# A change to a kernel

A Trainium2 kernel in raw Bass. Each change is traced through the code before it is run; then its result is given, and at the end why.

## The inputs

The reference program's inputs, by name, type and shape:

~~~text
L0_attn_hidden_states: float32 [8, 512, 128]
L0_attn_norm_w: float32 [128]
L0_attn_in_proj_w: float32 [128, 5152]
L0_attn_conv_w: float32 [3072, 4]
L0_attn_conv_b: float32 [3072]
L0_attn_dt_bias: float32 [32]
L0_attn_A_log: float32 [32]
L0_attn_D: float32 [32]
L0_attn_gate_norm_w: float32 [2048]
L0_attn_out_proj_w: float32 [2048, 128]
L0_ffn_ln1_g: float32 [128]
L0_ffn_ln1_b: float32 [128]
L0_ffn_w1: float32 [512, 128]
L0_ffn_b1: float32 [512]
L0_ffn_ln2_g: float32 [512]
L0_ffn_ln2_b: float32 [512]
L0_ffn_w2: float32 [128, 512]
L0_ffn_b2: float32 [128]
~~~

## The kernel

This version passes the check below. Parts that the changes do not touch are left out, as marked.

~~~python
from contextlib import ExitStack
import numpy as np
import concourse.bass as bass
from concourse import mybir
F32 = mybir.dt.float32
F32R = mybir.dt.float32r
BF16 = mybir.dt.bfloat16
ALU = mybir.AluOpType
ACT = mybir.ActivationFunctionType
AX_X = mybir.AxisListType.X
P = 128
NB, S, DM = 8, 512, 128
H, HP, G, NS, KW = 32, 64, 8, 64, 4
DI = H * HP
CH = S // P
NCH = NB * CH
UNITS, R = G // 2, 4
SLOTS = UNITS * R
TILES = 10
CONVS = 6
HID = 512
HT = HID // P
EPS = 1e-5
MAGIC = 1.5 * 2.0 ** 23
Z0, X0, B0, C0, DT0 = 0, DI, 2 * DI, 2 * DI + G * NS, 2 * DI + 2 * G * NS
DPROJ = DT0 + H
PLAN = [[2], [3, 4], [0, 1], [5]]
CONV_ORDER = [(q, t) for q in range(UNITS) for r in range(R) for t in PLAN[r]]
NCONV = len(CONV_ORDER)
def tap_numbers():
    found, n = {}, 0
    for q in range(UNITS):
        for r in range(R):
            for shift in range(1, KW):
                for t in PLAN[r]:
                    found[q, t, shift] = n
                    n += 1
    return found
TAP = tap_numbers()
NTAP = len(TAP)
LAG_SSD, LAG_M, LAG_STATE, LAG_Y, LAG_SUM, LAG_VAR, LAG_FACTOR, LAG_NORM, LAG_OUT = 4, 5, 6, 7, 8, 12, 13, 14, 15
NXW = 2 * (CH - 1)
SUM_SLOTS, QUANT_SLOTS, QUANT_END = (5, 6), (6, 7), 12
EARLY_STEPS = {12: -2, 13: -1, 14: 0}
XN_SLOT = 7
XO_SLOT = LAG_OUT
def back(b, n, lag):
    m = n - lag
    while m < 0:
        b, m = b - 1, m + SLOTS
    if isinstance(b, int) and not 0 <= b < NB:
        return None
    return b, m
def following(b):
    return None if isinstance(b, int) and b + 1 >= NB else b + 1
def misc_plan():
    plan = []
    for q in range(UNITS):
        for r in range(R):
            n = 4 * q + r
            plan.append((n, "xt", LAG_SSD, 0))
            plan.append((n, "s", LAG_STATE, 0))
            if r == 0:
                plan.append((n, "var", LAG_VAR, 0))
                plan += [(n, "cb", LAG_SSD, 0), (n, "cb", LAG_SSD, 1)]
            if r == 1:
                plan.append((n, "bt", LAG_M, 0))
# ... lines 68 to 73 left out
MISC = misc_plan()
DT_STEPS = 16
ROOT_STEPS = (2, 10)
EARLY_ROWS = {1: (1, 2), 2: (3, 4), 3: (5, 6, 7)}
PROJ = [(4 * q + r, t) for q in range(UNITS) for r in range(R) for t in PLAN[r] + ["z"]]
assert len(PROJ) % 2 == 0
FIRST_BANKS = (0, 4, 1, 5, 6, 7)
assert len(MISC) % 2 == 0
def log1p_series(degree=9):
    fit = np.polynomial.chebyshev.Chebyshev.interpolate(lambda x: np.log1p(0.5 + 0.5 * x) / (0.5 + 0.5 * x), degree)
    return [float(c) * 2.0 ** k for k, c in enumerate(np.polynomial.chebyshev.cheb2poly(fit.coef))]
def build(nc, hid_in, norm_w, in_w, conv_w, conv_b, dt_bias, a_log, d_skip, gnorm_w, out_w,
          ln1_g, ln1_b, w1, b1, ln2_g, ln2_b, w2, b2, out):
    ctx = ExitStack()
    with ctx:
        def sb(name, shape, dt=F32):
            return ctx.enter_context(nc.sbuf_tensor(name, shape, dt))
        def pb(name, shape, dt=F32):
            return ctx.enter_context(nc.psum_tensor(name, shape, dt))
        def sem(name):
            return ctx.enter_context(nc.semaphore(name))
# ... lines 95 to 116 left out
        dt_all = sb("dt_all", [P, NCH, H])
        spread = sb("spread", [P, R, 3, S])
        da_dram = nc.dram_tensor("decay_scratch", (H, NB * S), F32, kind="Internal").ap()
        pr_dram = nc.dram_tensor("product_scratch", (H, NB * S), F32, kind="Internal").ap()
        xn_dram = nc.dram_tensor("xn_scratch", (P, NCH, DM), F32, kind="Internal").ap()
        res_dram = nc.dram_tensor("residual_scratch", (P, NCH, DM), F32, kind="Internal").ap()
        x1_dram = nc.dram_tensor("x1_scratch", (P, NCH, DM), F32, kind="Internal").ap()
# ... lines 124 to 134 left out
        cdec = sb("cdec", [P, 4, S])
        pend = sb("pend", [P, 4, CH])
        xw = sb("xw", [P, 2, CH - 1, P])
        hpk = sb("hpk", [P, 2, CH - 1, NS])
# ... lines 139 to 146 left out
        def xn_of(ring, b):
            return ring[:, bass.ds(b % 2, 1), :].rearrange("p a s -> p (a s)")
        def chan_of(q, t):
            return 0 if t == 0 else 1 + (CONVS - 1) * (q % 2) + t - 1
        bank = [pb(f"bank{i}", [P, S]) for i in range(8)]
        proj_bank, ident_bank, misc_bank, y_bank, out_bank = bank[0:2], bank[3], bank[4:6], (bank[6], bank[2]), bank[7]
        def tile_bank(b, n, t):
            if isinstance(b, int) and b == 0 and n < R and t != "z":
                return bank[FIRST_BANKS[CONV_ORDER.index((0, t))]]
            return proj_bank[PROJ.index((n, t)) % 2]
# ... lines 157 to 205 left out
        rows_stored = [sem("rows_stored_even"), sem("rows_stored_odd")]
        spread_loaded = [sem(f"spread_loaded_{i}") for i in range(R)]
        wo_scaled = sem("wo_scaled")
        proj_ready = sem("proj_ready")
# ... lines 210 to 229 left out
        scanned = sem("scanned")
        cdec_done = sem("cdec_done")
        pend_done = sem("pend_done")
        m_done = sem("m_done")
        s_ready = sem("s_ready")
        hstep = sem("hstep")
        y_ready = sem("y_ready")
        skipped = sem("skipped")
        gated_done = sem("gated_done")
# ... lines 239 to 283 left out
        def after(eng, s, per, b, i):
            if isinstance(b, int) and b * per + i + 1 <= 0:
                return
            eng.wait_ge(s, b * per + (i + 1))
        def xdt_there(eng, b, m):
            after(eng, xdt_done, 2 * CH * SLOTS, b, 2 * CH * (m + 1) - 1)
        def raw_t(i):
            return work[:, 1024 * i:1024 * i + 1024].rearrange("p (c d) -> p c d", d=DM)
# ... lines 292 to 311 left out
        def ffn_steps(step, loop):
            step(1, 1, 0)
            with loop(1, NB // 2 - 1) as k:
                step(k * 2, 0, k)
                step(k * 2 + 1, 1, k)
            for i in range(NB - 2, NB + 2):
                step(i, i % 2, i // 2)
        def early(step, b, n):
            if b == NB and n in EARLY_STEPS:
                i = EARLY_STEPS[n]
                step(i, i % 2, i // 2)
        def there(i, shift):
            return not isinstance(i, int) or 0 <= i + shift < NB
        def reach(eng, s, value, per, more=0):
            if isinstance(value, int) and value * per + more <= 0:
                return
            eng.wait_ge(s, value * per + more)
        def tile_sources(q):
            found = []
            bsrc = raw_w2[:, P * q:P * q + P]
            csrc = raw_w2[:, G * NS + P * q:G * NS + P * q + P]
            found.append((0, (bsrc, lambda w: w[:, q, 0, :])))
            found.append((1, (csrc, lambda w: w[:, q, 1, :])))
            for t0, at in ((2, X0), (CONVS, Z0)):
                src = raw_w[:, at + 512 * q:at + 512 * q + 512].rearrange("p (a r d) -> p r a d", a=2, r=R)
                found.append((t0, (src, lambda w, t0=t0: w[:, q, t0:t0 + R, :].rearrange("p r (a d) -> p r a d", a=2))))
            return found
        NSMALL = 2 + 2 * UNITS * 4 + 4 + 4
        def misc_position(kind, n, k=0):
            return [j for j, x in enumerate(MISC) if x[0] == n and x[1] == kind][k]
        def misc_of(kind, n, k=0):
            return misc_bank[misc_position(kind, n, k) % 2][:, :]
        block = ctx.enter_context(nc.Block())
        @block.sync
        def _(sp):
            x_v = hid_in.rearrange("b (c p) d -> p (b c) d", p=P)
            for i in range(4):
                sp.dma_start(xg[i], x_v[:, 8 * i:8 * i + 8, :]).then_inc(x_loaded[i], 16)
            with nc.allow_non_contiguous_dma(reason="small parameters"):
                sp.dma_start(nw[:, :], norm_w.rearrange("(p o) -> p o", o=1)).then_inc(w2_loaded, 16)
            sp.dma_start(raw_w2, in_w[:, 4096:DPROJ]).then_inc(w2_loaded, 16)
            sp.dma_start(raw_w, in_w[:, 0:4096]).then_inc(w_loaded, 16)
            with nc.allow_non_contiguous_dma(reason="small parameters"):
                sp.dma_start(dtb[:, :], dt_bias.rearrange("(o h) -> o h", o=1).broadcast_to([P, H])).then_inc(small_loaded, 16)
                sp.dma_start(alog[:, :], a_log.rearrange("(o h) -> o h", o=1).broadcast_to([P, H])).then_inc(small_loaded, 16)
                for a in range(2):
                    half = slice(HP * a, HP * a + HP)
                    for q in range(UNITS):
                        sp.dma_start(cw[half, q, 2:CONVS, :],
                                     conv_w[0:DI].rearrange("(q a r p) k -> q a p r k", q=UNITS, a=2, r=R)[q, a]).then_inc(small_loaded, 16)
                        sp.dma_start(cb_bias[half, q, 2:CONVS],
                                     conv_b[0:DI].rearrange("(q a r p) -> q a p r", q=UNITS, a=2, r=R)[q, a]).then_inc(small_loaded, 16)
                        sp.dma_start(gnw[half, R * q:R * q + R],
                                     gnorm_w.rearrange("(q a r p) -> q a p r", q=UNITS, a=2, r=R)[q, a]).then_inc(small_loaded, 16)
                        sp.dma_start(dskip[half, R * q:R * q + R],
                                     d_skip.rearrange("(q a r) -> q a r", q=UNITS, a=2)[q, a:a + 1].broadcast_to([HP, R])).then_inc(small_loaded, 16)
                for t, at in ((0, DI), (1, DI + G * NS)):
                    sp.dma_start(cw[:, :, t, :], conv_w[at:at + G * NS].rearrange("(q p) k -> p q k", p=P)).then_inc(small_loaded, 16)
                    sp.dma_start(cb_bias[:, :, t], conv_b[at:at + G * NS].rearrange("(q p) -> p q", p=P)).then_inc(small_loaded, 16)
                sp.dma_start(fg1[:, :], ln1_g.rearrange("(p o) -> p o", o=1)).then_inc(small_loaded, 16)
                sp.dma_start(fb1[:, :], ln1_b.rearrange("(p o) -> p o", o=1)).then_inc(small_loaded, 16)
                sp.dma_start(fg2[:, :], ln2_g.rearrange("(t p) -> p t", p=P)).then_inc(small_loaded, 16)
                sp.dma_start(fb2[:, :], ln2_b.rearrange("(t p) -> p t", p=P)).then_inc(small_loaded, 16)
            for a in range(2):
                src = out_w.rearrange("(q a r p) d -> a p q r d", q=UNITS, a=2, r=R)[a]
                for q in range(UNITS):
                    sp.dma_start(w_out[HP * a:HP * a + HP, R * q:R * q + R, :], src[:, q]).then_inc(wo_loaded, 16)
            for i in range(4):
                sp.wait_ge(xn_done, i + 1)
                sp.dma_start(xn_dram[:, 8 * i:8 * i + 8, :], raw_t(i)).then_inc(xn_stored, 16)
            for i in range(4):
                sp.wait_ge(resid, i + 1)
                sp.dma_start(res_dram[:, 8 * i:8 * i + 8, :], xg[i]).then_inc(res_stored, 16)
            sp.wait_ge(res_stored, 64)
            sp.wait_ge(xn_stored, 64)
            def store_rows(i):
                sp.wait_ge(rows_ready, i + 1)
                sp.dma_start(da_dram[:, S * i:S * i + S], da_stage[i % 2]).then_inc(rows_stored[i % 2], 16)
                sp.dma_start(pr_dram[:, S * i:S * i + S], pr_stage[i % 2]).then_inc(rows_stored[i % 2], 16)
            def spread_rows(b, m):
                q, r = divmod(m, R)
                tok = bass.ds(b * S, S)
                after(sp, cdec_done, SLOTS, b, m - R)
                after(sp, pend_done, SLOTS, b, m - R)
                head = 8 * q + r
                sp.dma_start(spread[:, r, 0:2, :], da_dram[head:head + 5:4, tok].unsqueeze(0).broadcast_to([P, 2, S])).then_inc(spread_loaded[r], 16)
                for a in range(2):
                    sp.dma_start(spread[HP * a:HP * a + HP, r, 2, :],
                                 pr_dram[head + 4 * a:head + 4 * a + 1, tok].broadcast_to([HP, S])).then_inc(spread_loaded[r], 16)
            def residual_turn(b):
                if not (isinstance(b, int) and b < 2):
                    sp.wait_ge(x1_done, b - 1)
                    sp.dma_start(x1_dram[:, bass.ds((b - 2) * CH, CH), :], r_stage[:, :, :]).then_inc(x1_stored, 16)
                    sp.wait_ge(x1_stored, (b - 1) * 16)
                sp.dma_start(r_stage[:, :, :], res_dram[:, bass.ds((b - 1) * CH, CH), :]).then_inc(res_loaded, 16)
            def slot(b, n):
                if n == 0 and following(b) is not None:
                    sp.wait_ge(xnt_ready, b + 1)
                    sp.dma_start(xn_stage[:, :, :], xn_dram[:, bass.ds((b + 1) * CH, CH), :]).then_inc(staged, 16)
                if n == 2 and not (isinstance(b, int) and b == 0):
                    residual_turn(b)
                spread_rows(b, n)
            store_rows(0)
            sp.wait_ge(rows_stored[0], 32)
            for n in range(R):
                slot(0, n)
            for i in range(1, NB):
                store_rows(i)
            for k in range(2):
                sp.wait_ge(rows_stored[k], 32 * NB // 2)
            for n in range(R, SLOTS):
                slot(0, n)
            for n in range(SLOTS):
                slot(1, n)
            with sp.Fori(2, NB - 1) as b:
                for n in range(SLOTS):
                    slot(b, n)
            for n in range(SLOTS):
                slot(NB - 1, n)
            residual_turn(NB)
            sp.wait_ge(silu_done, NB * NCONV)
            sp.dma_start(qw[:, 0, :].rearrange("p (t d) -> p t d", d=DM), w1.rearrange("(t p) d -> p t d", p=P)).then_inc(q_load, 16)
            sp.dma_start(qw[:, 1, :], w2).then_inc(q_load, 16)
            def load(i, par):
                reach(sp, f_xn, i, CH, CH)
                sp.dma_start(fx[:, par, :, :], x1_dram[:, bass.ds((i + 2) * CH, CH), :]).then_inc(f_loaded[par], 16)
            def step(i, par, k):
                if there(i, 2) and not (isinstance(i, int) and i <= 1):
                    load(i, par)
            sp.wait_ge(m_done, NB * SLOTS)
            sp.wait_ge(y_ready, NB * SLOTS)
            for i in range(-2, 0):
                load(i, i % 2)
            sp.dma_start(bias1[:, :], b1.rearrange("(o h) -> o h", o=1).broadcast_to([P, HID])).then_inc(b1_load, 16)
            sp.dma_start(bias2[:, :], b2.rearrange("(o h) -> o h", o=1).broadcast_to([P, DM])).then_inc(b_load, 16)
            for i in range(0, 2):
                load(i, i % 2)
            sp.wait_ge(x1_done, NB)
            sp.dma_start(x1_dram[:, (NB - 1) * CH:NB * CH, :], r_stage[:, :, :]).then_inc(x1_stored, 16)
            sp.wait_ge(x1_stored, 16 * NB)
            sp.dma_start(fres, x1_dram).then_inc(b_load, 16)
            ffn_steps(step, sp.Fori)
            sp.wait_ge(f_stored, 16 * NB)
        @block.gpsimd
        def _(gp):
            gp.memset(ident4[:, :], 0.0).then_inc(consts, 1)
            gp.memset(neghalf[:, :], -0.5).then_inc(consts, 1)
            gp.memset(eps_c[:, :], EPS).then_inc(consts, 1)
            gp.memset(zeros, 0.0).then_inc(consts, 1)
            gp.memset(blockones[:, :], 0.0).then_inc(consts, 1)
            gp.wait_ge(consts, 5)
# ... lines 463 to 478 left out
            def slot(b, n):
# ... lines 480 to 487 left out
                if back(b, n, LAG_NORM) is not None:
# ... lines 489 to 492 left out
                    gp.tensor_tensor(gated[:, v % 2, m % R, :], gated[:, v % 2, m % R, :], rbs[:, :], ALU.mult).then_inc(normed, 1)
                if back(b, n, LAG_SSD) is not None:
                    bb, m = back(b, n, LAG_SSD)
                    if m % R == 0:
                        after(gp, silu_done, NCONV, bb, CONV_ORDER.index((m // R, 1)))
                    after(gp, spread_loaded[m % R], 48 * UNITS, bb, 48 * (m // R) + 47)
                    after(gp, y_ready, SLOTS, bb, m - R)
                    gp.tensor_tensor(cdec[:, m % R, :], spread[:, m % R, 2, :], chan[:, chan_of(m // R, 1), :], ALU.mult).then_inc(cdec_done, 1)
                ssd = back(b, n, LAG_M)
                if ssd is not None:
                    bb, m = ssd
                    mq, mr = divmod(m, R)
                    after(gp, cb_copied, 2 * UNITS, bb, 2 * mq + 1)
# ... lines 506 to 518 left out
            def step(i, par, k):
# ... lines 520 to 529 left out
                    reach(gp, f_nrm, i, CH, -CH)
                    gp.tensor_tensor(r_h, ve_h, neghalf[:, 0:CH], ALU.pow).then_inc(f_hr, 1)
                if there(i, -1):
                    if isinstance(i, int) and i == 1:
                        gp.wait_ge(b_load, 32)
                    rest = fres[:, bass.ds((i - 1) * CH, CH), :]
                    gp.tensor_tensor(rest, rest, bias2[:, :].unsqueeze(1).broadcast_to([P, CH, DM]), ALU.add).then_inc(f_xb, 1)
            for n in range(SLOTS):
                slot(0, n)
            with gp.Fori(1, NB - 1) as b:
                for n in range(SLOTS):
                    slot(b, n)
            for b in (NB - 1, NB):
                for n in range(SLOTS):
                    slot(b, n)
                    early(step, b, n)
            gp.wait_ge(xo_ready, NB)
            ffn_steps(step, gp.Fori)
        @block.scalar
        def _(act):
            for i in range(4):
                act.wait_ge(cent, i + 1)
                act.activation(raw_t(i), xc[i], ACT.Square).then_inc(sqd, 1)
            for k in range(2):
                act.wait_ge(rstep_v, ROOT_STEPS[k])
                act.activation(root, var_eps, ACT.Sqrt).then_inc(rstep_a, 1)
            for b in range(NB):
                if b == 1:
                    act.wait_ge(w2_loaded, 32)
                    act.activation(raw_w2, raw_w2, ACT.Copy, scale=nw[:, :]).then_inc(w_norm, 1)
                act.wait_ge(xn_t, b + 1)
                if b >= 2:
                    act.wait_ge(dt_mm, b - 1)
                act.activation(xn_cm[b % 2][:, :], bank[b % 2][:, :], ACT.Copy).then_inc(xn_copied, 1)
            act.wait_ge(xnt_ready, 1)
            act.activation(xn_hi[:, 0, :], bank[6][:, :], ACT.Copy).then_inc(hi_done, 1)
            act.wait_ge(dt_raw, 2)
            act.activation(wk[1], wk[0], ACT.Abs).then_inc(raw_parts, 1)
            act.wait_ge(raw_parts, 1)
            act.activation(wk[1], wk[1], ACT.Exp, scale=-1.0).then_inc(dtstep_a, 1)
            act.wait_ge(dt_aux, 2)
            act.activation(aexp[:, :, :], aexp[:, :, :], ACT.Exp).then_inc(dtstep_a, 1)
            act.wait_ge(w_loaded, 16)
            act.activation(raw_w, raw_w, ACT.Copy, scale=nw[:, :]).then_inc(w_norm, 1)
            act.wait_ge(w_norm, 2)
            for q in range(UNITS):
                for t0, src in tile_sources(q):
                    act.activation(src[1](w_hi), src[0], ACT.Copy).then_inc(whi, 1)
            act.wait_ge(wo_loaded, 16 * 2 * UNITS)
            act.wait_ge(small_loaded, NSMALL * 16)
            for k in range(SLOTS):
                act.activation(w_out[:, k, :], w_out[:, k, :], ACT.Copy, scale=gnw[:, k:k + 1]).then_inc(wo_scaled, 1)
            act.wait_ge(dtstep_v, DT_STEPS)
            act.activation(wk[4], wk[4], ACT.Exp, scale=-1.0).then_inc(dtstep_a, 1)
            act.wait_ge(dtstep_a, 3)
            act.wait_ge(xn_stored, 64)
            def rows(i):
                act.wait_ge(da_t, i + 1)
                if i >= 2:
                    act.wait_ge(rows_stored[i % 2], 32 * (i // 2))
                act.activation(da_stage[i % 2], bank[2][0:H, :], ACT.Copy).then_inc(da_copied, 1)
            rows(0)
            act.wait_ge(res_stored, 64)
            def slot(b, n):
                q, r = divmod(n, R)
                real = not (isinstance(b, int) and b == NB)
                weigh = back(b, n, LAG_M)
                if weigh is not None:
                    bb, m = weigh
                    mr = m % R
                    after(act, scanned, 2 * SLOTS, bb, 2 * m + 1)
                    xdt_there(act, bb, m)
                    after(act, s_ready, SLOTS, bb, m - 2)
                    for c in range(CH - 1):
                        for a in range(2):
                            half = slice(HP * a, HP * a + HP)
                            act.activation(xw[:, mr % 2, c, half], xdt[:, mr, P * c + HP * a:P * c + HP * a + HP], ACT.Copy,
                                           scale=lm[:, mr, a, P * c + P - 1:P * c + P]).then_inc(xw_done, 1)
                if real:
                    for t in PLAN[r]:
                        ci = CONV_ORDER.index((q, t))
                        after(act, proj_ready, NCONV, b, ci)
                        after(act, silu_done, NCONV, b, ci - 4)
                        act.activation(conv[:, ci % 4, :], tile_bank(b, n, t)[:, :], ACT.Identity,
                                       scale=cw[:, q, t, KW - 1:KW], bias=cb_bias[:, q, t:t + 1]).then_inc(acc_init, 1)
                prev = back(b, n, 1)
                if prev is not None:
                    bb, m = prev
                    pq, prr = divmod(m, R)
                    for t in PLAN[prr]:
                        i = CONV_ORDER.index((pq, t))
                        after(act, tap, NTAP, bb, TAP[pq, t, KW - 1])
                        if t == 0:
                            after(act, bt_ready, UNITS, bb, pq - 1)
                            after(act, cb_ready, 2 * UNITS, bb, 2 * (pq - 1) + 1)
                        elif t == 1:
                            after(act, cdec_done, SLOTS, bb, 4 * (pq - 2) + 3)
                        else:
                            after(act, skipped, SLOTS, bb, 4 * (pq - 2) + t - 2)
                        act.activation(chan[:, chan_of(pq, t), :], conv[:, i % 4, :], ACT.Silu).then_inc(silu_done, 1)
                ssd = back(b, n, LAG_SSD)
                if isinstance(b, int) and (b, n) == (0, LAG_SUM):
                    for k in range(2):
                        act.wait_ge(rows_stored[k], 32 * NB // 2)
                if ssd is not None:
                    bb, m = ssd
                    after(act, xt_ready, SLOTS, bb, m)
                    after(act, y_ready, SLOTS, bb, m - 4)
                    for c in range(CH):
                        for a in range(2):
                            at = P * c + HP * a
                            head = 8 * (m // R) + 4 * a + r
                            dt_h = dt_all[:, bass.ds(bb * CH + c, 1), head:head + 1].rearrange("p c h -> p (c h)")
                            act.activation(xdt[:, r, at:at + HP], misc_of("xt", n)[:, at:at + HP], ACT.Copy, scale=dt_h).then_inc(xdt_done, 1)
                yy = back(b, n, LAG_SUM)
                if yy is not None:
                    bb, m = yy
                    after(act, gated_done, SLOTS, bb, m)
                    v = m // R
                    if m % R == 0:
                        after(act, var_ready, UNITS, bb, v - 2)
                        after(act, ssum_step, 3 * UNITS, bb, 3 * v - 1)
                        dst = ssum[:, v % 2, :]
                    else:
                        after(act, ssum_step, 3 * UNITS, bb, 3 * v + m % R - 2)
                        dst = sq[:, :]
                    act.activation(dst, gated[:, v % 2, m % R, :], ACT.Square).then_inc(sq_done, 1)
                if r == 1 and back(b, n, LAG_FACTOR) is not None:
                    bb, m = back(b, n, LAG_FACTOR)
                    v = m // R
                    after(act, rstd_done, UNITS, bb, v)
                    after(act, rbc_ready, UNITS, bb, v - 1)
                    act.activation(rexp[:, :, :], rtok[:, :].unsqueeze(2).broadcast_to([P, 2 * CH, HP]), ACT.Copy).then_inc(rexp_done, 1)
                if n == XN_SLOT and following(b) is not None:
                    after(act, xnt_ready, 1, b, 1)
                    act.activation(xn_of(xn_hi, following(b)), misc_of("xn", n), ACT.Copy).then_inc(hi_done, 1)
                if n == XO_SLOT - 1 and back(b, n, SLOTS) is not None:
                    bb, _ = back(b, n, SLOTS)
                    after(act, out_step, SLOTS, bb, SLOTS - 1)
                    after(act, xo_ready, 1, bb, -1)
                    act.activation(ocm[:, :], out_bank[:, :], ACT.Copy).then_inc(out_copied, 1)
                if r == 0 and back(b, n, LAG_VAR) is not None:
                    bb, m = back(b, n, LAG_VAR)
# ... lines 673 to 677 left out
                if r == 1 and back(b, n, LAG_M) is not None:
# ... lines 679 to 681 left out
                    after(act, s_ready, SLOTS, bb, m - 1)
                    act.activation(bt[:, :, :], misc_of("bt", n).rearrange("p (c d) -> p c d", c=CH), ACT.Copy).then_inc(bt_copied, 1)
                if ssd is not None:
                    bb, m = ssd
                    after(act, z_ready, SLOTS, bb, m)
                    after(act, gated_done, SLOTS, bb, m - 4)
                    act.activation(gate[:, m % R, :], tile_bank(b, n, "z")[:, :], ACT.Silu).then_inc(gate_done, 1)
                if r == 0 and ssd is not None:
                    bb, m = ssd
                    v = m // R
                    for a in range(2):
                        after(act, cb_ready, 2 * UNITS, bb, 2 * v + a)
                        after(act, m_done, SLOTS, bb, m - 1)
                        act.activation(cbs[:, a, :], misc_of("cb", n, a), ACT.Copy).then_inc(cb_copied, 1)
                if r == 1 and back(b, n, LAG_FACTOR) is not None:
                    bb, m = back(b, n, LAG_FACTOR)
                    v = m // R
                    after(act, rbc_ready, UNITS, bb, v)
                    after(act, normed, SLOTS, bb, 4 * v - 1)
                    act.activation(rbs[:, :], misc_of("rbc", n), ACT.Copy).then_inc(rbc_copied, 1)
            def step(i, par, k):
                if there(i, 0):
# ... lines 704 to 728 left out
            for b in (NB - 1, NB):
                for n in range(SLOTS):
# ... lines 731 to 735 left out
                    if (b, n) == (NB, QUANT_END):
                        for k in range(2):
                            act.wait_ge(q_t, k + 1)
                            act.activation((w1t, w2t)[k][:, :], bank[2 + k][:, :], ACT.Copy).then_inc(q_copied, 1)
                    early(step, b, n)
            act.wait_ge(xo_ready, NB)
# ... lines 742 to 744 left out
        def _(dve):
            V = nc.vector
            for i in range(4):
# ... lines 748 to 752 left out
                V.tensor_tensor(xc[i], xg[i],
                                stat[:, 32 + 8 * i:40 + 8 * i].unsqueeze(2).broadcast_to([P, 8, DM]),
                                ALU.subtract).then_inc(cent, 1)
            for i in range(4):
# ... lines 757 to 760 left out
            def rchain(ins):
                nonlocal step
                step += 1
                ins.then_inc(rstep_v, 1)
                dve.wait_ge(rstep_v, step)
# ... lines 766 to 781 left out
            def scaled(out, i, factor):
                return V.tensor_tensor(out, xc[i], factor[:, 8 * i:8 * i + 8].unsqueeze(2).broadcast_to([P, 8, DM]), ALU.mult)
            for i in range(4):
                scaled(raw_t(i), i, r12).then_inc(xn_done, 1)
# ... lines 786 to 793 left out
            def chain(ins):
                nonlocal step
                step += 1
                ins.then_inc(dtstep_v, 1)
                dve.wait_ge(dtstep_v, step)
            dve.wait_ge(dt_mm, NB)
            raw3 = wk[0].rearrange("p (c h) -> p c h", h=H)
            for k in range(2):
                V.tensor_tensor(raw3[:, 16 * k:16 * k + 16, :], bank[2 + k][:, :].rearrange("p (c h) -> p c h", h=H),
                                dtb[:, :].unsqueeze(1).broadcast_to([P, 16, H]), ALU.add).then_inc(dt_raw, 1)
            dve.wait_ge(hi_done, 1)
            V.tensor_tensor(xn_lo[:, 0, :], bank[6][:, :], xn_hi[:, 0, :].bitcast(F32), ALU.subtract).then_inc(lo_done, 1)
            dve.wait_ge(raw_parts, 1)
            chain(V.tensor_scalar(wk[0], wk[0], 0.0, None, ALU.max))
            series = log1p_series()
            dve.wait_ge(dtstep_a, 1)
            chain(V.tensor_scalar(wk[2], wk[1], -0.5, None, ALU.add))
            chain(V.tensor_scalar(wk[3], wk[2], series[-1], None, ALU.mult))
            for c in series[-2:0:-1]:
                chain(V.scalar_tensor_tensor(out=wk[3], in0=wk[3], scalar=c, in1=wk[2], op0=ALU.add, op1=ALU.mult))
            chain(V.scalar_tensor_tensor(out=wk[3], in0=wk[3], scalar=series[0], in1=wk[1], op0=ALU.add, op1=ALU.mult))
            chain(V.tensor_tensor(dt_all[:, :, :].rearrange("p c h -> p (c h)"), wk[3], wk[0], ALU.add))
            dve.wait_ge(dtstep_a, 2)
            dve.wait_ge(resid, 4)
            w4 = wk[4].rearrange("p (c h) -> p c h", h=H)
            chain(V.tensor_tensor(w4, dt_all[:, :, :], aexp[:, 0:1, :].broadcast_to([P, NCH, H]), ALU.mult))
            chain(V.tensor_scalar(wk[4], wk[4], 200.0, None, ALU.min))
            chain(V.tensor_tensor(w4, w4, aexp[:, 1:2, :].broadcast_to([P, NCH, H]), ALU.mult))
            assert step == DT_STEPS, step
            def rows(i):
                dve.wait_ge(da_copied, i + 1)
                if i >= 2:
                    dve.wait_ge(rows_stored[i % 2], 32 * (i // 2))
                for c in range(CH):
                    tok = slice(P * c, P * c + P)
                    V.tensor_tensor_scan(pr_stage[i % 2][:, tok], da_stage[i % 2][:, tok], zeros[:, :], 1.0,
                                         ALU.mult, ALU.add).then_inc(pr_scan, 1)
                dve.wait_ge(pr_scan, CH * (i + 1))
                V.memset(da_stage[i % 2].rearrange("p (c i) -> p c i", c=CH)[:, :, 0:1], 0.0).then_inc(rows_ready, 1)
            rows(0)
            dve.wait_ge(res_stored, 64)
            dve.wait_ge(xn_stored, 64)
            def slot(b, n):
                q, r = divmod(n, R)
                real = not (isinstance(b, int) and b == NB)
                ssd, state, yy = back(b, n, LAG_SSD), back(b, n, LAG_STATE), back(b, n, LAG_Y)
                def scans():
                    bb, m = ssd
                    after(dve, y_ready, SLOTS, bb, m - 4)
                    if isinstance(bb, int) and (bb, m) == (0, 0):
                        dve.wait_ge(wlo, 4 * UNITS)
                        dve.wait_ge(ident_ready, 1)
                    after(dve, spread_loaded[m % R], 48 * UNITS, bb, 48 * (m // R) + 47)
                    for a in range(2):
                        V.tensor_tensor_scan(lm[:, m % R, a, :], spread[:, m % R, a, :], ident_bank[:, :], 0.0,
                                             ALU.mult, ALU.add).then_inc(scanned, 1)
                def taps(shift):
                    for t in PLAN[r]:
                        ci = CONV_ORDER.index((q, t))
                        if shift == 1:
                            after(dve, acc_init, NCONV, b, ci)
                        else:
                            after(dve, tap, NTAP, b, TAP[q, t, shift - 1])
                        V.scalar_tensor_tensor(out=conv[:, ci % 4, shift:S], in0=tile_bank(b, n, t)[:, 0:S - shift],
                                               scalar=cw[:, q, t, KW - 1 - shift:KW - shift],
                                               in1=conv[:, ci % 4, shift:S], op0=ALU.mult, op1=ALU.add).then_inc(tap, 1)
                def state_step(c):
                    bb, m = state
                    sbank = misc_of("s", n)
                    if c == 0:
                        after(dve, s_ready, SLOTS, bb, m)
                        after(dve, y_ready, SLOTS, bb, m - 2)
                        V.tensor_copy(hpk[:, m % 2, 0, :], sbank[:, 0:NS]).then_inc(hstep, 1)
                    else:
                        after(dve, hstep, 3 * SLOTS, bb, 3 * m + c - 1)
                        V.scalar_tensor_tensor(out=hpk[:, m % 2, c, :], in0=hpk[:, m % 2, c - 1, :],
                                               scalar=pend[:, m % R, c:c + 1], in1=sbank[:, NS * c:NS * c + NS],
                                               op0=ALU.mult, op1=ALU.add).then_inc(hstep, 1)
                def chunk_products():
                    bb, m = ssd
                    V.tensor_copy(pend[:, m % R, :].unsqueeze(2),
                                  spread[:, m % R, 2, :].rearrange("p (c i) -> p c i", c=CH)[:, :, P - 1:P]).then_inc(pend_done, 1)
                def skip():
                    bb, m = yy
                    v, mr = divmod(m, R)
                    after(dve, y_ready, SLOTS, bb, m)
                    after(dve, out_step, SLOTS, bb, m - 8)
                    V.scalar_tensor_tensor(out=gated[:, v % 2, mr, :], in0=chan[:, chan_of(v, 2 + mr), :],
                                           scalar=dskip[:, m:m + 1], in1=y_bank[m % 2][:, :],
                                           op0=ALU.mult, op1=ALU.add).then_inc(skipped, 1)
                one_tile = len(PLAN[r]) == 1
                if ssd is not None:
                    scans()
                if real:
                    taps(1)
                if state is not None and not one_tile:
                    state_step(0)
                if real:
                    taps(2)
                if state is not None:
                    state_step(0 if one_tile else 1)
                if real:
                    taps(3)
                if state is not None:
                    state_step(1 if one_tile else 2)
                if ssd is not None:
                    chunk_products()
                if state is not None and one_tile:
                    state_step(2)
                if yy is not None:
                    skip()
                if n == XN_SLOT and following(b) is not None:
                    after(dve, hi_done, 1, b, 1)
                    V.tensor_tensor(xn_of(xn_lo, following(b)), misc_of("xn", n), xn_of(xn_hi, following(b)).bitcast(F32),
                                    ALU.subtract).then_inc(lo_done, 1)
                if n == XO_SLOT and back(b, n, SLOTS) is not None:
                    bb, _ = back(b, n, SLOTS)
                    after(dve, xo_ready, 1, bb, 0)
                    dve.wait_ge(res_loaded, bb * 16 + 16)
                    xs = r_stage[:, :, :]
                    V.tensor_tensor(xs, misc_of("xo", n).rearrange("p (c d) -> p c d", d=DM), xs, ALU.add).then_inc(x1_done, 1)
            def step(i, par, k):
                def last_aggr(mv, bn, s):
                    V.bn_aggr(mv[:, CH - 1, :], bn[:, CH - 1, :]).then_inc(s, 1)
                if there(i, 2):
                    for c in range(CH):
                        if c == 0:
                            reach(dve, f_loaded[par], k, 16, 32)
                            reach(dve, f_xn, i, CH, 2 * CH)
                        else:
                            reach(dve, f_xstats, i, CH, 2 * CH + c)
                        V.bn_stats(bn_x[:, c, :], fx[:, par, c, :]).then_inc(f_xstats, 1)
                        if c > 0:
                            V.bn_aggr(mv_x[:, c - 1, :], bn_x[:, c - 1, :]).then_inc(f_xaggr, 1)
                    reach(dve, f_xstats, i, CH, 3 * CH)
                    if not there(i, 0):
                        last_aggr(mv_x, bn_x, f_xaggr)
                if there(i, 0):
                    for c in range(CH):
                        reach(dve, f_mm1, i, CH, c + 1)
                        reach(dve, f_gelu, i, CH, c + 1 - CH)
                        if isinstance(i, int) and i == 0:
                            dve.wait_ge(b1_load, 16)
                        V.tensor_tensor(fh[:, c, :], h_bank[c][:, :], bias1[:, :], ALU.add).then_inc(f_h, 1)
                        if c == 0 and there(i, 2):
                            last_aggr(mv_x, bn_x, f_xaggr)
                if there(i, -1):
                    for c in range(CH):
                        reach(dve, f_gelu, i, CH, c + 1 - CH)
                        reach(dve, f_hstats, i, CH, c - CH)
                        if c == 0:
                            reach(dve, f_nrm, i, CH, -CH)
                        V.bn_stats(bn_h[:, c, :], fge[:, 1 - par, c, :]).then_inc(f_hstats, 1)
                        if c > 0:
                            V.bn_aggr(mv_h[:, c - 1, :], bn_h[:, c - 1, :]).then_inc(f_haggr, 1)
                    reach(dve, f_hstats, i, CH)
                if there(i, 2):
                    reach(dve, f_xr, i, 1, 3)
                    reach(dve, f_t, i, 1, 2)
                    for c in range(CH):
                        V.tensor_scalar(fxn[:, c, :], fx[:, par, c, :], mv_x[:, c, 0:1], r_x[:, c:c + 1],
                                        ALU.subtract, ALU.mult).then_inc(f_xn, 1)
                        if c == 0 and there(i, -1):
                            last_aggr(mv_h, bn_h, f_haggr)
                elif there(i, -1):
                    last_aggr(mv_h, bn_h, f_haggr)
                def result():
                    if there(i, -2):
                        reach(dve, f_mm2, i, 1, -1)
                        reach(dve, f_xb, i, 1, -1)
                        place = fres[:, bass.ds((i - 2) * CH, CH), :]
                        V.tensor_tensor(place, bank[5][:, :].rearrange("p (c d) -> p c d", d=DM), place, ALU.add).then_inc(f_out, 1)
                def normalise_hidden():
                    if there(i, -1):
                        reach(dve, f_hr, i, 1)
                        for c in range(CH):
                            V.tensor_scalar(fge[:, 1 - par, c, :], fge[:, 1 - par, c, :], mv_h[:, c, 0:1], r_h[:, c:c + 1],
                                            ALU.subtract, ALU.mult).then_inc(f_nrm, 1)
# ... lines 972 to 986 left out
                def qchain(ins):
                    nonlocal qn
                    qn += 1
                    ins.then_inc(q_step, 1)
                    dve.wait_ge(q_step, qn)
# ... lines 992 to 1015 left out
        def _(pe):
            MM, TR = nc.tensor.matmul, nc.tensor.transpose
            pe.wait_ge(consts, 8)
            def transpose_xn(src, dst):
                for c in range(CH):
                    last = TR(dst[:, P * c:P * c + P], src[:, c, :], ident)
                last.then_inc(xnt_ready, 1)
            def dt_products(b):
                pe.wait_ge(xn_copied, b + 1)
                pe.wait_ge(w_norm, 1)
                for c in range(CH):
                    at = H * (CH * (b % 4) + c)
                    last = MM(bank[2 + b // 4][:, at:at + H], xn_cm[b % 2][:, P * c:P * c + P], w_dt, start=True, stop=True)
                last.then_inc(dt_mm, 1)
# ... lines 1030 to 1042 left out
            def rows(i):
                if i >= 1:
                    pe.wait_ge(da_copied, i)
                for c in range(CH):
                    at = (CH * i + c) * H
                    last = TR(bank[2][0:H, P * c:P * c + P], wk[4][:, at:at + H], ident)
                last.then_inc(da_t, 1)
            MM(ident_bank[:, :], ident, ident4[:, :], start=True, stop=True).then_inc(ident_ready, 1)
            rows(0)
            def misc_free(b, n, kind, k=0):
# ... lines 1053 to 1074 left out
                elif pkind == "s":
                    after(pe, hstep, 3 * SLOTS, wb, 3 * wm + 2)
                elif pkind == "var":
                    after(pe, var_copied, UNITS, wb, wm // R)
                elif pkind == "rbc":
                    after(pe, rbc_copied, UNITS, wb, wm // R)
                elif pkind == "xo":
                    xdt_there(pe, bb, pn - LAG_SSD)
                    after(pe, x1_done, 1, wb, 0)
            def proj_free(b, i):
                bb = b
                while True:
# ... lines 1087 to 1091 left out
                    pn, pt = PROJ[i]
                    who = back(bb, pn, LAG_SSD if pt == "z" else 0)
                    if who is not None:
                        break
# ... lines 1096 to 1113 left out
            def slot(b, n):
                q, r = divmod(n, R)
                real = not (isinstance(b, int) and b == NB)
                ssd = back(b, n, LAG_SSD)
                if isinstance(b, int) and b == 0 and r == 0:
                    pe.wait_ge(wlo, 4 * (q + 1))
# ... lines 1120 to 1122 left out
                if isinstance(b, int) and (b, n) == (0, LAG_OUT):
                    pe.wait_ge(wo_scaled, SLOTS)
                if ssd is not None:
                    bb, m = ssd
                    mq, mr = divmod(m, R)
                    after(pe, silu_done, NCONV, bb, CONV_ORDER.index((mq, 2 + mr)))
# ... lines 1129 to 1155 left out
                if yy is not None:
                    bb, m = yy
                    mr = m % R
                    after(pe, m_done, SLOTS, bb, m)
                    after(pe, hstep, 3 * SLOTS, bb, 3 * m + 2)
                    after(pe, cdec_done, SLOTS, bb, m)
                    after(pe, skipped, SLOTS, bb, m - 2)
                    for c in range(CH):
# ... lines 1164 to 1168 left out
                    for c in range(1, CH):
                        tok = slice(P * c, P * c + P)
                        for a in range(2):
                            half = slice(HP * a, HP * a + HP)
                            last = MM(y_bank[m % 2][half, tok], hpk[half, m % 2, c - 1, :], cdec[half, mr, tok], start=False, stop=(c == CH - 1))
                    last.then_inc(y_ready, 1)
                if r == 0 and back(b, n, LAG_VAR) is not None:
                    bb, m = back(b, n, LAG_VAR)
# ... lines 1177 to 1182 left out
                if r == 1 and back(b, n, LAG_M) is not None:
# ... lines 1184 to 1188 left out
                    last.then_inc(bt_ready, 1)
                if ssd is not None:
                    project(b, n, "z", ssd)
                if r == 0 and ssd is not None:
                    bb, m = ssd
                    v = m // R
                    after(pe, silu_done, NCONV, bb, CONV_ORDER.index((v, 1)))
# ... lines 1196 to 1274 left out
_INS = ["L0_attn_hidden_states", "L0_attn_norm_w", "L0_attn_in_proj_w", "L0_attn_conv_w", "L0_attn_conv_b",
# ... lines 1276 to 1278 left out
def kernel(**inputs):
# ... lines 1280 to 1283 left out
    for name in _INS:
        a = np.ascontiguousarray(inputs[name])
        arrays[f"in_{name}"] = a
        args.append(nc.dram_tensor(f"in_{name}", a.shape, mybir.dt.from_np(a.dtype), kind="ExternalInput").ap())
    out = nc.dram_tensor("out_tokens", (NB, S, DM), F32, kind="ExternalOutput").ap()
# ... lines 1289 to 1292 left out
~~~

## The check

Each version is built for the chip and then run in the instruction-level simulator with its race detector on. The run must end, and the outputs must be finite and agree with the reference within bounds. A version can fail by a data race, a semaphore race, a deadlock, NaN or inf, wrong values, a read of memory that it has not written, or a refusal by the build. The simulator fills memory that was never written with NaN and refuses most reads of bytes that still belong to an earlier tile.

## Change 1, to the kernel above

~~~diff
--- before.py
+++ after.py
@@ -391,8 +391,7 @@
             def spread_rows(b, m):
                 q, r = divmod(m, R)
                 tok = bass.ds(b * S, S)
-                after(sp, cdec_done, SLOTS, b, m - R)
-                after(sp, pend_done, SLOTS, b, m - R)
+                after(sp, y_ready, SLOTS, b, m - R)
                 head = 8 * q + r
                 sp.dma_start(spread[:, r, 0:2, :], da_dram[head:head + 5:4, tok].unsqueeze(0).broadcast_to([P, 2, S])).then_inc(spread_loaded[r], 16)
                 for a in range(2):
@@ -594,6 +593,12 @@
                 q, r = divmod(n, R)
                 real = not (isinstance(b, int) and b == NB)
                 weigh = back(b, n, LAG_M)
+                if back(b, n, LAG_SSD) is not None:
+                    bb, m = back(b, n, LAG_SSD)
+                    after(act, spread_loaded[r], 48 * UNITS, bb, 48 * (m // R) + 47)
+                    after(act, hstep, 3 * SLOTS, bb, 3 * (m - R) + 2)
+                    act.activation(pend[:, r, :].unsqueeze(2), spread[:, r, 2, :].rearrange("p (c i) -> p c i", c=CH)[:, :, P - 1:P],
+                                   ACT.Copy).then_inc(pend_done, 1)
                 if weigh is not None:
                     bb, m = weigh
                     mr = m % R
@@ -861,6 +866,7 @@
                     bb, m = state
                     sbank = misc_of("s", n)
                     if c == 0:
+                        after(dve, pend_done, SLOTS, bb, m)
                         after(dve, s_ready, SLOTS, bb, m)
                         after(dve, y_ready, SLOTS, bb, m - 2)
                         V.tensor_copy(hpk[:, m % 2, 0, :], sbank[:, 0:NS]).then_inc(hstep, 1)
@@ -869,10 +875,6 @@
                         V.scalar_tensor_tensor(out=hpk[:, m % 2, c, :], in0=hpk[:, m % 2, c - 1, :],
                                                scalar=pend[:, m % R, c:c + 1], in1=sbank[:, NS * c:NS * c + NS],
                                                op0=ALU.mult, op1=ALU.add).then_inc(hstep, 1)
-                def chunk_products():
-                    bb, m = ssd
-                    V.tensor_copy(pend[:, m % R, :].unsqueeze(2),
-                                  spread[:, m % R, 2, :].rearrange("p (c i) -> p c i", c=CH)[:, :, P - 1:P]).then_inc(pend_done, 1)
                 def skip():
                     bb, m = yy
                     v, mr = divmod(m, R)
@@ -896,8 +898,6 @@
                     taps(3)
                 if state is not None:
                     state_step(1 if one_tile else 2)
-                if ssd is not None:
-                    chunk_products()
                 if state is not None and one_tile:
                     state_step(2)
                 if yy is not None:
~~~

### Trace

1. Hunk by hunk.
- SP `spread_rows`: the waits on `cdec_done` and `pend_done` of index m - R become one wait on `y_ready` of m - R. It gates the DMAs into `spread[:, r, ...]`.
- ACT `slot`: a new first block with LAG_SSD waits on `spread_loaded[r]` and on `hstep`, copies every 128th element of `spread[:, r, 2, :]` into `pend[:, r, :]`, and increments `pend_done`.
- DVE `state_step`: c == 0 gains a wait on `pend_done`.
- DVE `chunk_products` and its call are removed, so `pend_done` is no longer incremented by DVE.

2. Overwriting `spread`. The printed readers of row r for index m are DVE `scans` (planes 0 and 1), Pool `cdec` (plane 2) and now the ACT copy (plane 2). Does `y_ready(m - R)` cover all three?
- Before its y matmuls the PE runs `after(pe, cdec_done, SLOTS, bb, m)`, which covers Pool.
- It also runs `after(pe, hstep, 3 * SLOTS, bb, 3 * m + 2)`. That third hstep follows c == 0, which now has `after(dve, pend_done, SLOTS, bb, m)`, so the ACT read is covered.
- For scans, ACT xw waits `after(act, scanned, 2 * SLOTS, bb, 2 * m + 1)`, and the DVE queue runs scans of m at slot m + 4, ahead of its hstep at slot m + 6. The Trainium skill's PSUM page calls the VectorE queue strict FIFO, and many later DVE instructions separate the two.

All three readers precede the new load.

3. The first loads. For (0, 0) to (0, 3), `b * per + i + 1` with i = m - 4 gives -3, -2, -1, 0, so `after` returns. For (0, 4) the value is 1, meaning y of unit 0. For (1, 0) it is 16 - 4 + 1 = 13, y of (0, 12). For (7, 15) it is 112 + 12 = 124, y of (7, 11). The indices match the former user of each row.

4. Semaphore ambiguity on `spread_loaded[r]`. Each turn adds 48: one DMA of 16 and two of 16. Could turn k+1 add increments while a waiter still waits for turn k? DVE, Pool and ACT all pass their waits before hstep, cdec_done and pend_done, all upstream of the `y_ready` that SP awaits. The ACT target for (0, 0) is 48, for (0, 4) 96, for (1, 0) 192 + 48 = 240: full multiples of one turn. Partial DMA counts cannot satisfy it, as the DMA page of the Trainium skill requires of such waits.

5. Overwriting `pend`. Old readers are the `scalar=pend[:, m % R, c:c + 1]` steps with c = 1 and 2. ACT waits `after(act, hstep, 3 * SLOTS, bb, 3 * (m - R) + 2)`. For m = 3, batch 0, the value is -3 + 2 + 1 = 0, skipped; for m = 4 it is 3, the three steps of unit 0. For (b, 0) with symbolic b it is 48b - 9, which equals 48(b - 1) + 39, the third step of (b - 1, 12). The old reads have completed, since each step increments on completion.

6. Reading `pend`. DVE waits for 16·bb + m + 1 of `pend_done` at c == 0, and c = 1, 2 follow on the same queue and also wait on hstep. ACT produces one increment per unit in order. RAW across engines is thus closed by the new line. The former waiter on `pend_done`, SP, has been changed too.

7. Deadlock, steady state. ACT at the head of slot n (m = n - 4) now needs spread of m, hence `y_ready(n - 8)`, issued by PE in slot n - 1. Behind that wait now sit the xw of n - 5, acc_init of slot n and Silu of slot n - 1's tiles. Does PE need any of them before y of n - 8?
- m_done(n - 8) comes from Pool slot n - 3, cdec from Pool slot n - 4, the hsteps from DVE slot n - 2, skipped(n - 10) from DVE slot n - 3.
- xw of n - 5 feeds state LAG_STATE at slot n + 1.
- The xt of PE slot n - 1 is unit n - 5, whose Silu was issued by ACT slot n - 4.
- acc_init of slot n: DVE `scans` at slot n already begins with `after(dve, y_ready, SLOTS, bb, m - 4)`, ahead of that slot's taps, so no bank freed by slot n's taps can be needed earlier by this y.

The hstep wait looks back to DVE slot n - 2, whose taps use acc_init of slot n - 2. The new DVE wait at slot n needs ACT's slot n - 2 head. All edges run backwards. The middles of `slot`, `project`, `proj_free` and `misc_free` are partly left out.

8. Deadlock at SP. Loads for unit n now go out after PE slot n + 3 and are used from slot n + 4. Other SP work behind them: the `xn_stage` load of (b, 0) follows the spread of (b - 1, 15), which needs y of (b - 1, 11) at PE slot (b, 2); the `xn` result is used at XN_SLOT 7. `residual_turn` at (b, 2) follows y of (b - 1, 13), PE slot (b, 4); its data is needed at XO_SLOT 15. Its `x1_done` wait of b - 1 is met at DVE (b - 1, 15). Enough room in both cases.

9. Start-up. Could ACT's wait in slot 4 block the remaining `rows(i)`? Spread of units 0 to 3 is issued after `rows_stored[0]` of 32 only, before `store_rows(1)`, so slots 4 to 7 get data independently. EARLY_ROWS puts rows 1 to 7 in slots 1 to 3. Slot 8 needs unit 4, issued after all rows are stored and y of unit 0, PE slot 7. No cycle appears.

10. The end. For b = NB, `back(NB, n, 4)` gives (7, 12) to (7, 15) for n = 0 to 3 and None later, so 128 copies are issued, matching the 128 states. SP's FFN loads after those of `w1` and `w2` wait `y_ready` of NB * SLOTS, after every pend and spread reader.

11. Legality and values. The copy's input is [P, 4, 1] with step 128, its output [P, 4, 1], both fp32 in SBUF with dim 0 as partitions; `ACT.Copy` without scale leaves the values unchanged. `r` equals m % R as LAG_SSD is 4. The names `bb, m` are reassigned in the xw block before its use.

12. Weighing. No fault found. The riskiest new access is the SP overwrite of `spread` against the ACT read of plane 2; it is closed by `after(dve, pend_done, SLOTS, bb, m)` through hstep into `y_ready`. The remaining doubt is an ordering in the unseen parts. The forecast is a pass.

Verdict before the run: it passes the check (chance of passing: 86 in 100).

### Result

The version passed the check. It also gave the right result on a Trainium2 chip.

## Why change 1 passed

A near version failed with a data race:

~~~text
RaceCondition: Single-core race (core 0)
WRITE(spread) without proper synchronization with prior op READ(spread) which is DVE instruction #121, but this WRITE is only synchronized with DVE instructions through #117. The current op is SDMA packets on HWDGE queue of SP (qSPDynamicHW) engines 0,1,2,3,4,5,6,7,8,9,10,11,12,13,14,15 (#94 on engine 0).
[cut]
~~~

From that version to this one:

~~~diff
--- before.py
+++ after.py
@@ -392,5 +392,5 @@
                 q, r = divmod(m, R)
                 tok = bass.ds(b * S, S)
-                after(sp, cdec_done, SLOTS, b, m - R)
+                after(sp, y_ready, SLOTS, b, m - R)
                 head = 8 * q + r
                 sp.dma_start(spread[:, r, 0:2, :], da_dram[head:head + 5:4, tok].unsqueeze(0).broadcast_to([P, 2, S])).then_inc(spread_loaded[r], 16)
~~~

The place most easily broken is the reuse of `spread[:, r, ...]`, since the change takes the last DVE reader of plane 2 away. Before it, SP's wait on `pend_done` came from the DVE copy in `chunk_products()`, which DVE issued after that slot's scans, so that wait also ordered the scans before the new load. Once the copy runs on ACT, `pend_done` no longer says anything about the scans of the same unit.

The near version kept only `after(sp, cdec_done, SLOTS, b, m - R)`. That covers the Pool multiply, which needs no scan of its own unit. Its message reports the SP DMA writing `spread` after a DVE read, #121, with DVE ordered only through #117. The only DVE readers of `spread` now printed are the two `tensor_tensor_scan`s, so #121 is likely one of them.

In this version SP waits on `y_ready` of m - R. PE waits on `after(pe, hstep, 3 * SLOTS, bb, 3 * m + 2)` and on `cdec_done` before y. DVE issues that hstep at slot m + 6, after the scans at m + 4, and c == 0 waits on `pend_done`. So one wait covers the scans, the Pool read and the ACT read. The rule is from the message: a write must be ordered after every earlier reader on another engine. The queue's strict FIFO is stated by the Trainium skill's PSUM page.

The trace in hindsight. The forecast was right. Step 2 decided it: it lists all three readers of the row and takes each through `hstep` or `cdec_done` into `y_ready`. Recounted: 124 for (7, 15), 240 for (1, 0), 48b - 9 and 128 copies all hold.

Step 12 names the ACT read as the riskiest access; the near version's message names a DVE read instead, which step 2 had closed. Step 7 said that parts of `slot`, `project`, `proj_free` and `misc_free` are left out, and step 9 rests on `EARLY_ROWS` calls for `rows(i)` that are not printed. The result settles that no deadlock came from those parts in the run. No second fault was named.

To carry over. When a read moves to another engine and its semaphore had guarded a buffer's reuse, list every remaining reader on the old engine and check that the new wait comes after each of them, not only after the moved read.
